# A change to a kernel

A Trainium2 kernel in raw Bass. Each change is traced through the code before it is run; then its result is given, and at the end why.

## The inputs

From the reference program:

~~~python
kernel_name = 'mk_decoder_postln_d2_seqx_r8_660d67'
~~~

The reference program's inputs, by name, type and shape:

~~~text
x: float32 [4, 256, 256]
ctx_512: float32 [4, 256, 64]
L0_attn_Wq: float32 [256, 256]
L0_attn_Wk: float32 [64, 256]
L0_attn_Wv: float32 [64, 256]
L0_attn_memory: float32 [64, 64]
L0_attn_memory_norm: float32 [64, 1]
L0_attn_memory_weight: float32 [1]
L0_xattn_Wq: float32 [64, 64]
L0_xattn_Wk: float32 [64, 64]
L0_xattn_gamma_raw: float32 []
L0_ffn_w_gate: float32 [256, 8]
L0_ffn_wi_0: float32 [8, 256, 128]
L0_ffn_wi_1: float32 [8, 256, 128]
L0_ffn_wo: float32 [8, 128, 256]
L1_attn_rms1_w: float32 [256]
L1_attn_rms2_w: float32 [256]
L1_attn_Wq: float32 [256, 1536]
L1_attn_Wk: float32 [256, 1536]
L1_attn_Wv: float32 [256, 3072]
L1_attn_Wa: float32 [256, 32]
L1_attn_Wb: float32 [256, 32]
L1_attn_Wg: float32 [256, 3072]
L1_attn_dt_bias: float32 [32]
L1_attn_A_log: float32 [32]
L1_attn_conv_q_w: float32 [1536, 4]
L1_attn_conv_k_w: float32 [1536, 4]
L1_attn_conv_v_w: float32 [3072, 4]
L1_attn_gnorm_w: float32 [96]
L1_attn_Wo: float32 [3072, 256]
L1_attn_W1: float32 [256, 704]
L1_attn_W3: float32 [256, 704]
L1_attn_W2: float32 [704, 256]
L1_xattn_Wq: float32 [256, 256]
L1_xattn_Wkv_expand: float32 [512, 64]
L1_xattn_Wout: float32 [256, 256]
L1_ffn_router_w: float32 [8, 256]
L1_ffn_shared_gate: float32 [176, 256]
L1_ffn_shared_up: float32 [176, 256]
L1_ffn_shared_down: float32 [256, 176]
L1_ffn_w_gate: float32 [8, 176, 256]
L1_ffn_w_up: float32 [8, 176, 256]
L1_ffn_w_down: float32 [8, 256, 176]
~~~

## The kernel

This version passes the check below. Parts that the changes do not touch are left out, as marked.

~~~python
import numpy as np
import concourse.bass as bass
from concourse import mybir
from contextlib import ExitStack
F32 = mybir.dt.float32
BF16 = mybir.dt.bfloat16
ALU = mybir.AluOpType
ACT = mybir.ActivationFunctionType
AX = mybir.AxisListType
P = 128
B, S, D = 4, 256, 256
N = B * S
NT = N // P
ST = S // P
DC = D // P
DCTX = 64
LN_EPS = 1e-5
class Steps:
    def __init__(self, eng, sem, passed):
        self.eng, self.sem, self.passed, self.base, self.k = eng, sem, passed, 0, 0
    def done(self, ins):
        ins.then_inc(self.sem, 1)
        self.k += 1
    def wait(self, alone=False, behind=0):
        self.eng.wait_ge(self.sem, self.base + self.k - behind)
        if alone:
            self.eng.sem_inc(self.passed, 1)
    def enter(self, i, per):
        self.before, self.per = self.base + self.k, per
# ... lines 30 to 33 left out
def build(nc, A, out, stages=6, start=0):
    ctx = ExitStack()
    with ctx:
        def sb(name, shape, dt=F32):
            return ctx.enter_context(nc.sbuf_tensor(name, shape, dt))
        def sem(name):
            return ctx.enter_context(nc.semaphore(name))
# ... lines 41 to 45 left out
        def wk(name, shape, dt=F32):
            n = int(np.prod(shape[1:]))
            words = -(-n // (2 if dt == BF16 else 1))
            words += words % 2
            ap = arena[0:shape[0], arena_at[0]:arena_at[0] + words]
            arena_at[0] += words
            assert arena_at[0] <= ARENA, (name, arena_at[0])
            ap = (ap.bitcast(BF16) if dt == BF16 else ap)[:, 0:n]
            dims = " ".join(f"d{i}" for i in range(1, len(shape)))
            return ap.rearrange(f"p ({dims}) -> p {dims}", **{f"d{i}": shape[i] for i in range(1, len(shape))})
        ps = ctx.enter_context(nc.psum_tensor("ps", [P, 8, 512], F32))
        bank = [ps[:, i, :] for i in range(8)]
# ... lines 58 to 60 left out
        res = sb("res", [P, NT, D])
        ident = sb("ident", [P, P])
        ident_bf = sb("ident_bf", [P, P], BF16)
        stats = sb("stats", [P, NT, 6])
        mv = sb("mv", [P, NT, 2])
        rstd = sb("rstd", [P, NT])
        dve_steps = sem("dve_steps")
        pool_steps = sem("pool_steps")
        act_steps = sem("act_steps")
        dve_passed = sem("dve_passed")
        pool_passed = sem("pool_passed")
        x_loaded = sem("x_loaded")
        consts_ready = sem("consts_ready")
        var_ready = sem("var_ready")
        rstd_ready = sem("rstd_ready")
        ln_done = sem("ln_done")
# ... lines 77 to 89 stand in the diff
            dve.tensor_scalar(rstd[:, :], mv[:, :, 1], LN_EPS, None, ALU.add).then_inc(var_ready, 1)
            dve.wait_ge(rstd_ready, layer)
            st.done(dve.reciprocal(rstd[:, :], rstd[:, :]))
            st.wait()
            for t in range(NT):
                dve.tensor_scalar(x_tok[:, t, :], res[:, t, :], mv[:, t, 0:1], rstd[:, t:t + 1],
                                  ALU.subtract, ALU.mult).then_inc(ln_done, 1)
        def rstd_act(act, layer):
            act.wait_ge(var_ready, layer)
            act.activation(rstd[:, :], rstd[:, :], ACT.Sqrt).then_inc(rstd_ready, 1)
        def transpose_x_pe(pe, layer):
            for half in range(2):
                for c in range(DC):
                    for j in range(4):
                        t = 4 * half + j
                        if c == 0:
                            pe.wait_ge(ln_done, NT * layer + t + 1)
# ... lines 107 to 109 left out
        def store_xT_act(act, turn, reorder):
            n = 0
            for half in range(2):
                for c in range(DC):
# ... lines 114 to 119 left out
                    act.activation(dst, src, ACT.Copy).then_inc(xT_ready, 1)
# ... lines 121 to 405 left out
        def attn0_act(act):
# ... lines 407 to 409 left out
            def store_q(t):
                act.wait_ge(a0_proj, PROJ[f"q{t}"])
                act.activation(a0_qtok[:, t, :], bank[6][:, 0:QW], ACT.Copy).then_inc(a0_act_stored, 1)
# ... lines 413 to 427 left out
            for n in range(2 * QC):
                act.wait_ge(a0_proj, PROJ[f"qA{n}"])
                act.activation(a0_qA[:, n % QC, (n // QC) * 512:(n // QC + 1) * 512], bank[1 + n][:, :], ACT.Copy)\
# ... lines 431 to 438 left out
            def queries(x):
# ... lines 440 to 442 left out
                act.activation(a0_qm[:, x % 2, :], bank[SB + q_slot[x] % TB][:, 0:S], ACT.Copy).then_inc(a0_probs, 1)
            def ctx_sigmoids():
                act.wait_ge(x1_loaded, 32)
                act.activation(x1_g[:, 1:2], x1_g[:, 0:1], ACT.Sigmoid).then_inc(x1_gamma, 1)
                act.wait_ge(x1_sim_ready, B)
                act.activation(x1_sig[:, :, :, :].rearrange("p b a n -> p (b a n)"),
                               x1_sim[:, :, :, :].rearrange("p b a n -> p (b a n)"), ACT.Sigmoid).then_inc(x1_sig_ready, 1)
            def adjacency_T(b):
                act.wait_ge(a0_scores_T, a_slot[b] + 1)
                act.wait_ge(x1_gamma, 2)
                act.activation(x1_sim[:, b, :, :].rearrange("p a n -> p (a n)"), bank[SB + a_slot[b] % TB][:, :],
                               ACT.Copy, scale=x1_g[:, 2:3]).then_inc(a0_probs, 1)
            for h in range(STEPS0):
                if h == 2:
                    ctx_sigmoids()
                for x in outputs_at(h):
# ... lines 459 to 461 left out
                    act.activation(a0_oT[:, :], bank[7][:, 0:S], ACT.Copy).then_inc(a0_oT_ready, 1)
# ... lines 463 to 469 left out
        def attn0_pool(pool):
# ... lines 471 to 477 left out
            st.done(pool.tensor_tensor(res[:, :, :], res[:, :, :], x_tok[:, :, :], ALU.add))
            st.wait()
            def add_adjacency(b):
                both, flat = x1_sim[:, b, :, :], "p a n -> p (a n)"
                pool.wait_ge(a0_probs, a_slot[b] + 1)
                pool.tensor_tensor(x1_sig[:, b, :, :].rearrange(flat), x1_sig[:, b, :, :].rearrange(flat),
                                   x1_g[:, 2:3].to_broadcast([P, ST * S]), ALU.mult).then_inc(x1_scaled, 1)
                pool.wait_ge(x1_scaled, b + 1)
                pool.tensor_tensor(both.rearrange(flat), both.rearrange(flat), x1_sig[:, b, :, :].rearrange(flat),
                                   ALU.add).then_inc(x1_summed, 1)
            sums = {x: b for b in range(B) for x in range(len(CHUNKS))
                    if last_head[x] + TLAG + 2 >= ADJ_STEP[b] + 1 and (x == 0 or last_head[x - 1] + TLAG + 2 < ADJ_STEP[b] + 1)}
            for x, (b, c, nh) in enumerate(CHUNKS):
# ... lines 491 to 493 left out
                for a in range(ST):
                    out_t = res[:, b * ST + a, :].rearrange("p (g n) -> p g n", g=NQ)\
                        [:, :, c * HC * DH:(c * HC + nh) * DH]
                    ins = pool.tensor_tensor(out_t, out_t, a0_o[:, x % 2, a * NQ:(a + 1) * NQ, 0:nh * DH], ALU.add)
                ins.then_inc(a0_o_added, 1)
        MH = DH + 1
        def attn0_dve(dve):
# ... lines 501 to 503 left out
            st.done(dve.tensor_scalar(a0_w[:, 2:3], a0_w[:, 1:2], 1.0, None, ALU.add))
# ... lines 505 to 507 left out
            st.done(dve.tensor_scalar(a0_w[:, 3:4], a0_w[:, 2:3], -1.0, 1.0, ALU.mult, ALU.add))
            def store_qk(b, at):
# ... lines 510 to 512 left out
                dve.tensor_copy(x1_qk[:, b % 2, :], bank[at][0:DCTX, :]).then_inc(x1_qk_ready, 1)
            def store_sim(b, at):
                dve.wait_ge(x1_scores, b + 1)
                dve.tensor_scalar(x1_sim[:, b, :, :].rearrange("p a n -> p (a n)"), bank[at][:, :], X1_SCALE, None,
# ... lines 517 to 528 left out
            def drop_top(n):
                top, src = top_of(n)
                if n % ROUNDS == ROUNDS - 1:
                    dve.sem_inc(x1_steps, 1)
# ... lines 533 to 549 left out
            def store_k(half):
                dve.wait_ge(a0_proj, PROJ[f"k0{half}"])
                for hl in range(HC):
                    ins = dve.tensor_scalar(a0_km[:, hl, half * 512:(half + 1) * 512], bank[half][:, :],
                                            a0_kscale[:, hl:hl + 1], a0_kone[:, hl:hl + 1], ALU.mult, ALU.add)
# ... lines 555 to 590 left out
            def elu():
                dve.wait_ge(a0_exp, 2)
                st.done(dve.tensor_scalar(a0_neg[:, :, :], a0_qA[:, :, :], 0.0, -1.0, ALU.max, ALU.add))
                st.wait()
                dve.tensor_tensor(a0_elu[:, :, :], a0_elu[:, :, :], a0_neg[:, :, :], ALU.add).then_inc(a0_elu_ready, 1)
            def memory_part(t):
# ... lines 597 to 602 left out
                dve.tensor_tensor(res[:, t, :].rearrange("p (g n) -> p g n", n=DKV), dots[:, :, 0:DKV],
                                  a0_den[:, t, :].unsqueeze(2).to_broadcast([P, NQ, DKV]), ALU.mult)\
                    .then_inc(a0_mem_read, 1)
            def norm(x):
# ... lines 607 to 614 left out
                dve.tensor_tensor(a0_o[:, x % 2, :, 0:nh * DH].rearrange("p a (h d) -> p a h d", d=DH),
                                  o[:, :, :, 0:DH],
                                  a0_ri[:, x % 2, :, 0:nh].unsqueeze(3).to_broadcast([P, ST * NQ, nh, DH]),
                                  ALU.mult).then_inc(a0_max, 1)
            for h in range(STEPS0):
# ... lines 620 to 643 left out
                if h == 3:
                    dve.wait_ge(x1_gamma, 1)
                    dve.tensor_scalar(x1_g[:, 2:3], x1_g[:, 1:2], 0.5, None, ALU.mult)
                    dve.tensor_scalar(x1_g[:, 3:4], x1_g[:, 1:2], -1.0, 2.0, ALU.mult, ALU.add).then_inc(x1_gamma, 1)
            dve.wait_ge(a0_o_added, len(CHUNKS))
        def xattn0_dve(dve):
            st_ = chains["dve"]
            dve.wait_ge(x1_summed, B)
            dve.wait_ge(ln_done, 2 * NT)
# ... lines 653 to 660 left out
        E, DFF = 8, 128
# ... lines 662 to 669 left out
        def choose_two_dve(dve):
# ... lines 671 to 681 left out
            dve.sem_inc(rt_shifted, 1)
# ... lines 683 to 729 left out
        def moe0_stream(sp):
            with sp.Fori(0, E // 2) as e2:
                for i in range(2):
# ... lines 733 to 738 left out
                    sp.dma_start(m2_wo[i][:, :].unsqueeze(1),
                                 A["m2_wo"].rearrange("e p n -> p e n")[:, bass.ds(e, 1), :]).then_inc(m2_w[i], 16)
        def moe0_pe(pe):
            pe.sem_inc(m2_down, 8)
# ... lines 743 to 749 left out
            with pe.Fori(0, E // 2) as e2:
                for i in range(2):
                    e = e2 * 2 + i
                    def up(half):
                        pe.wait_ge(m2_hidden, e * 2 + half + 1)
                        for j in range(2):
                            for c in range(DC):
                                ins = pe.matmul(bank[2 * half + j][:, :], m2_wi[j][i][:, c, :],
                                                x_T[:, c, half * 512:(half + 1) * 512],
                                                start=(c == 0), stop=(c == DC - 1))
                        ins.then_inc(m2_up, 1)
                    def down(half):
                        pe.wait_ge(m2_hidden, e * 2 + half + 3)
                        for pair in range(2):
                            pe.wait_ge(m2_added, e * 4 + half * 2 + pair + 1)
                            for j in range(2):
                                ins = pe.matmul(bank[4 + 2 * half + pair][:, j * D:(j + 1) * D],
                                                m2_hid[half][:, (2 * pair + j) * P:(2 * pair + j + 1) * P],
                                                m2_wo[i][:, :], start=True, stop=True)
                            ins.then_inc(m2_down, 1)
# ... lines 770 to 781 left out
        def moe0_dve(dve):
            st = chains["dve"]
            dve.sem_inc(m2_hidden, 2)
            dve.sem_inc(m2_added, 4)
# ... lines 786 to 807 left out
            dve.wait_ge(m2_added, E * 4 + 4)
        arena_at[0] = 0
        H, DK, DV = 32, 48, 96
        HG, CK, NC, NB = 4, 64, 4, 2
# ... lines 812 to 917 left out
        def at(name, i):
            n, per = nth[name]
            return i * per + n
        def after(eng, name, i):
            if 0 <= i < NI:
                eng.wait_ge(G[name], at(name, i))
# ... lines 924 to 942 left out
        def rms_act(act, time, src):
# ... lines 944 to 946 left out
            for t in range(NT):
                if time == 0:
                    act.wait_ge(ln_done, NT * GDN_AT + t + 1)
# ... lines 950 to 955 left out
            for half in range(2):
                for c in range(DC):
# ... lines 958 to 963 left out
                    act.activation(dst, src_, ACT.Copy, scale=g3_rms[:, time, c:c + 1]).then_inc(rms_T, 1)
        def rms_dve(dve, time, src):
            st = chains["dve"]
            dve.wait_ge(rms_sum, NT * (time + 1))
            dve.tensor_scalar(g3_ms[:, :], g3_ms[:, :], 1.0 / D, 1e-5, ALU.mult, ALU.add).then_inc(rms_ms, 1)
# ... lines 969 to 995 left out
        def gdn_stream(sp):
# ... lines 997 to 1005 left out
            sp.wait_ge(ln_done, NT * (GDN_AT + 1))
# ... lines 1007 to 1031 left out
        def gdn_pe(pe):
# ... lines 1033 to 1328 left out
            for n in range(2 * FC):
                ic, half = n // 2, n % 2
# ... lines 1331 to 1350 left out
        def gdn_act(act):
# ... lines 1352 to 1366 left out
            for s in range(NI + 2):
# ... lines 1368 to 1370 left out
                def spread(name, x, y, m, w):
# ... lines 1372 to 1374 left out
                    act.activation(y[:, m, :, :], p, ACT.Copy, scale=g3_cw[:, hg, w + m, CS - 1:CS]).then_inc(G[name], 1)
# ... lines 1376 to 1419 left out
                def evict(src, name, dst):
                    after(act, src, j)
                    p = bank[2] if src[0] == "d" else bank[3]
                    act.activation(dst.rearrange("p h v -> p (h v)"), p[:, 0:GV], ACT.Copy).then_inc(G[name], 1)
                def gate(c):
                    after(act, f"g{c}", j)
                    act.activation(gt[:, c * HG:(c + 1) * HG, :].rearrange("p h v -> p (h v)"),
                                   bank_of(f"g{c}", j)[:, 0:GV], ACT.Silu).then_inc(G[f"gs{c}"], 1)
# ... lines 1428 to 1434 left out
                def keys(x):
# ... lines 1436 to 1439 left out
                    act.activation(kd[i % 2][:, 8 * x:8 * x + 8, :].rearrange("p u d -> p (u d)"),
                                   bank_of(f"tkk{x}", i)[:, :], ACT.Copy).then_inc(G[f"kd{x}"], 1)
# ... lines 1442 to 1527 left out
        def gdn_pool(pool):
# ... lines 1529 to 1531 left out
            pool.tensor_copy(x_tok[:, :, :], res[:, :, :]).then_inc(x_moved, 1)
# ... lines 1533 to 1536 left out
            pool.sem_inc(g3_cleared, 1)
# ... lines 1538 to 1547 left out
            for s in range(NI + 2):
                i, j, k = s, s - 1, s - 2
                front, back, outp = i < NI, 0 <= j < NI, 0 <= k < NI
                def decay_state(c):
                    hg, bp = j // 2, j % 2
                    after(pool, "S0" if c == 1 else "Sa1", j)
                    pool.tensor_tensor(Sd[:, :, :, :], St[:, :, :, :],
                                       egB[:, :, NC * bp + c, 2 * hg:2 * hg + 2].unsqueeze(3)
                                       .to_broadcast([P, NB, 2, DV]), ALU.mult).then_inc(G[f"Sd{c}"], 1)
# ... lines 1557 to 1580 left out
                def scale_keys():
                    after(pool, "cc", i)
                    after(pool, "kd1", i)
                    pool.tensor_tensor(kd[i % 2][:, :, :], kd[i % 2][:, :, :],
                                       cd[:, :].unsqueeze(2).to_broadcast([P, U, KP]), ALU.mult).then_inc(G["kdc"], 1)
# ... lines 1586 to 1590 left out
                def pairs():
# ... lines 1592 to 1599 left out
                    pool.tensor_tensor(W_c[:, :, :], W_c[:, :, :], ident_blk[:, :].unsqueeze(1).to_broadcast([P, U, BLK]),
                                       ALU.add).then_inc(G["T1"], 1)
# ... lines 1602 to 1626 left out
        def gdn_dve(dve):
# ... lines 1628 to 1641 left out
            dve.tensor_scalar(g3_t2[:, :, :], g3_t2[:, :, :], 1.0, None, ALU.add).then_inc(t3_one, 1)
# ... lines 1643 to 1653 left out
            for s in range(NI + 2):
                i, j, k = s, s - 1, s - 2
                front, back, outp = i < NI, 0 <= j < NI, 0 <= k < NI
                def conv(name, x, y, w, m, tap):
                    after(dve, f"c{name}{m}{tap - 1}" if tap else f"x{name}{m}", i)
                    dve.scalar_tensor_tensor(y[:, m, :, :], x[:, m, :, tap:tap + S], g3_cw[:, i // 2, w + m, tap:tap + 1],
                                             y[:, m, :, :], ALU.mult, ALU.add).then_inc(G[f"c{name}{m}{tap}"], 1)
# ... lines 1661 to 1678 left out
                def key_factors():
# ... lines 1680 to 1693 left out
                    dve.tensor_tensor(by_chunk(cd[:, :]), by_chunk(cc[:, :]),
                                      tabs[:, 3, NC * bp:NC * bp + NC, HG * hg:HG * hg + HG], ALU.mult)\
                        .then_inc(G["cc"], 1)
                def query_factors():
                    after(dve, "sqq1", i)
                    after(dve, "ms", i - 2)
                    st_.done(dve.tensor_reduce(ssq[i % 2][:, :], sqq[:, :, :], AX.X, ALU.add))
                    st_.wait()
                    dve.tensor_scalar(ssq[i % 2][:, :], ssq[i % 2][:, :], 1e-6, 1e-5 * DK, ALU.add, ALU.mult)\
# ... lines 1703 to 1707 left out
                def mask(n):
                    after(dve, f"y{n}", j)
                    dve.tensor_tensor(Yc[:, :, :], bank[0][:, 0:U * 16].rearrange("p (u n) -> p u n", u=U),
                                      y_mask[:, n, :].unsqueeze(1).to_broadcast([P, U, 16]), ALU.mult)\
# ... lines 1712 to 1722 left out
                def values(c):
# ... lines 1724 to 1727 left out
                    dve.tensor_tensor(R[:, c * HG:(c + 1) * HG, :],
                                      bank_of(f"tv{c}", j)[:, 0:GV].rearrange("p (h v) -> p h v", h=HG),
                                      irk[:, c * HG:(c + 1) * HG].unsqueeze(2).to_broadcast([P, HG, DV]), ALU.mult)\
# ... lines 1731 to 1735 left out
                def growth(c):
                    hg, bp = j // 2, j % 2
                    return tabs[:, 2, NC * bp + c, HG * hg:HG * hg + HG].rearrange("p (m hh) -> p hh m", hh=2)\
                        .unsqueeze(3).to_broadcast([P, 2, 2, DV])
# ... lines 1740 to 1750 left out
                def add_state(c):
# ... lines 1752 to 1754 left out
                    dve.tensor_tensor(St[:, :, :, :].rearrange("p b m v -> p b (m v)"),
                                      Sd[:, :, :, :].rearrange("p b m v -> p b (m v)"), ps[:, 0:2, 0:2 * DV], ALU.add)\
                        .then_inc(G[f"Sa{c}"], 1)
                def add_output(c):
# ... lines 1759 to 1761 left out
                    dve.tensor_tensor(Xc, Xc, bank[3][:, 0:GV].rearrange("p (h v) -> p h v", h=HG), ALU.add)\
# ... lines 1763 to 1782 left out
                def add_result(x):
                    after(dve, f"ou{x}", k)
                    t = NC * (k % 2) + 2 * x
                    if k >= 2:
                        after(dve, f"res{x}", k - 2)
                    dst = res[:, t:t + 2, :].rearrange("p t n -> p (t n)")
                    dve.tensor_tensor(dst, dst, bank_of(f"ou{x}", k)[:, :], ALU.add).then_inc(G[f"res{x}"], 1)
# ... lines 1790 to 1880 left out
            rms_dve(dve, 1, res)
            dve.wait_ge(rms_tok, 2 * NT)
            for half in range(2):
                st_.done(dve.tensor_tensor(x_tok[:, 4 * half:4 * half + 4, :], x_tok[:, 4 * half:4 * half + 4, :],
                                           res[:, 4 * half:4 * half + 4, :], ALU.add))
            for n in range(2 * FC):
                ic, half = n // 2, n % 2
                w_ = min(P, FF - ic * P)
                dve.wait_ge(f3_silu, n + 1)
                dve.tensor_tensor(f3_hid[0:w_, ic, half * 512:(half + 1) * 512], f3_act[n % 2][0:w_, :],
                                  bank[2 * (n % 2) + 1][0:w_, :], ALU.mult).then_inc(f3_hidden, 1)
            st_.wait()
            for n in range(4):
                dve.wait_ge(f3_down, n + 1)
                ins = dve.tensor_tensor(res[:, 2 * n:2 * n + 2, :].rearrange("p t n -> p (t n)"), bank[4 + n][:, :],
                                        x_tok[:, 2 * n:2 * n + 2, :].rearrange("p t n -> p (t n)"), ALU.add)
            st_.done(ins)
            st_.wait()
        def constants3_pool(pool):
# ... lines 1900 to 1911 left out
            for b in range(NB):
# ... lines 1913 to 1929 left out
            pool.sem_inc(g3_masks, 1)
# ... lines 1931 to 2019 left out
        def xattn1_pe(pe):
# ... lines 2021 to 2036 left out
            def scores(h):
                b, c = CH4[h]
                for u in units4_of(h):
# ... lines 2040 to 2042 left out
                    pe.matmul(s_bank[:, 0:PW], ident_bf[:, :], causal_bf[:, :], start=True, stop=False)
# ... lines 2044 to 2059 left out
            def scores_T(group):
                for u in group:
                    pe.wait_ge(x4_probs, max(q4_slot[u // XG], t4_slot[u] - XTB) + 1)
                    t_bank = bank[XB + t4_slot[u] % XTB]
                    pe.matmul(t_bank[:, 0:PW], ident_bf[:, :], causalT_bf[:, :], start=True, stop=False)
# ... lines 2065 to 2121 left out
        def xattn1_act(act):
            act.wait_ge(x4_cleared, 1)
            for n in range(0, 4, 2):
                act.wait_ge(x4_proj, 8 + n + 1)
                act.activation(x4_vx[:, 2 * n:2 * n + 2, :, 0:XD],
                               bank[n][:, :].rearrange("p (t h d) -> p t h d", t=2, h=XH), ACT.Copy)\
                    .then_inc(x4_act_stored, 1)
            for n in range(0, 4, 2):
                act.wait_ge(x4_proj, 12 + n + 1)
                act.activation(x4_qtok[:, 2 * n:2 * n + 2, :].rearrange("p t (h d) -> p t h d", d=XR)[:, :, :, 0:XD],
                               bank[4 + n][:, :].rearrange("p (t h d) -> p t h d", t=2, d=XD), ACT.Copy)\
                    .then_inc(x4_act_stored, 1)
            for n in range(0, 8, 2):
                act.wait_ge(x4_proj, 16 + n + 1)
                act.activation(x4_qA[:, n % 4, n // 4 * 512:(n // 4 + 1) * 512], bank[n][:, :], ACT.Copy)\
                    .then_inc(x4_act_stored, 1)
            for h in range(STEPS4):
                for x in chunk4(h - XLAG - 2):
# ... lines 2140 to 2142 left out
                    act.activation(x4_oT[:, :], bank[7][:, 0:S], ACT.Copy).then_inc(x4_oT_ready, 1)
                for x in chunk4(h - 1):
# ... lines 2145 to 2147 left out
                    act.activation(x4_qm[:, x % 3, :], bank[XB + q4_slot[x] % XTB][:, 0:S], ACT.Copy)\
# ... lines 2149 to 2156 left out
            for n in range(4):
                act.wait_ge(x4_of_blocks, n + 1)
                act.activation(x4_of[:, n % 2, (n // 2) * 512:(n // 2 + 1) * 512]
                               .rearrange("p (k b t) -> p b k t", k=4, b=2),
                               bank[n][:, :].rearrange("p (b k t) -> p b k t", k=4, b=2), ACT.Copy)\
# ... lines 2162 to 2169 left out
        def xattn1_dve(dve):
# ... lines 2171 to 2193 left out
            def norm(x):
# ... lines 2195 to 2201 left out
                dve.tensor_tensor(x4_o[:, b * ST:(b + 1) * ST, XG * c:XG * c + XG, :], o[:, :, :, 0:XD],
                                  x4_ri[:, x % 2, :, :].unsqueeze(3).to_broadcast([P, ST, XG, XD]), ALU.mult)\
# ... lines 2204 to 2209 left out
            for n in range(4):
                dve.wait_ge(x4_result, n + 1)
                ins = dve.tensor_tensor(res[:, 2 * n:2 * n + 2, :].rearrange("p t n -> p (t n)"), bank[4 + n][:, :],
                                        x_tok[:, 2 * n:2 * n + 2, :].rearrange("p t n -> p (t n)"), ALU.add)
# ... lines 2214 to 2216 left out
        IW = 176
        IC = 2
        IP = IW // IC
        m5_router = sb("m5_router", [P, DC, E])
        m5_sh = sb("m5_sh", [P, 2, DC, IW])
        m5_shd = sb("m5_shd", [IP, IC, D])
        m5_words = 2 * 2 * DC * IW + 2 * IC * D + E * DC * IW + E * IC * D // 2
        arena_at[0] = ARENA - 2 * DC * FF - m5_words
        m5_stage = [wk(f"m5_stage{i}", [P, 2, DC, IW]) for i in range(2)]
        m5_staged = [wk(f"m5_staged{i}", [IP, IC, D]) for i in range(2)]
        m5_gu = wk("m5_gu", [P, E, 2 * DC * IW], BF16)
        m5_dn = wk("m5_dn", [IP, E, IC * D], BF16)
# ... lines 2229 to 2245 stand in the diff
        m5_logits = sem("m5_logits")
        m5_logits_read = sem("m5_logits_read")
        m5_s_up = sem("m5_s_up")
        m5_s_sig = sem("m5_s_sig")
        m5_s_hid = sem("m5_s_hid")
        m5_s_down = sem("m5_s_down")
        m5_s_added = sem("m5_s_added")
        m5_up = sem("m5_up")
        m5_ge = sem("m5_ge")
        m5_sg = sem("m5_sg")
        m5_ue = sem("m5_ue")
        m5_he = sem("m5_he")
        m5_down = sem("m5_down")
        m5_de = sem("m5_de")
        m5_mul = sem("m5_mul")
        m5_acc = sem("m5_acc")
        def moe1_sync(sp):
            for dst, src in ((m5_router[:, :, :], A["m5_routerT"].rearrange("(c p) n -> p c n", p=P)),
                             (m5_sh[:, 0, :, :], A["m5_sgT"].rearrange("(c p) n -> p c n", p=P)),
                             (m5_sh[:, 1, :, :], A["m5_suT"].rearrange("(c p) n -> p c n", p=P)),
                             (m5_shd[:, :, :], A["m5_sdT"].rearrange("(c p) n -> p c n", p=IP))):
                sp.dma_start(dst, src).then_inc(m5_loaded, 16)
        def moe1_stream(sp):
            with sp.Fori(0, E // 2) as e2:
                for i in range(2):
                    e = e2 * 2 + i
                    sp.wait_ge(m5_cast, e + 1)
                    for j, name in enumerate(("m5_wgT", "m5_wuT")):
                        sp.dma_start(m5_stage[i][:, j, :, :].unsqueeze(1),
                                     A[name].rearrange("e (c p) n -> p e c n", p=P)[:, bass.ds(e, 1), :, :])\
                            .then_inc(m5_arrived[i], 16)
                    sp.dma_start(m5_staged[i][:, :, :].unsqueeze(1),
                                 A["m5_wdT"].rearrange("e (c p) n -> p e c n", p=IP)[:, bass.ds(e, 1), :, :])\
                        .then_inc(m5_arrived[i], 16)
        def moe1_cast_pool(pool):
            pool.sem_inc(m5_cast, 2)
            with pool.Fori(0, E // 2) as e2:
                for i in range(2):
                    e = e2 * 2 + i
                    pool.wait_ge(m5_arrived[i], (e2 + 1) * 48)
                    pool.sem_inc(pool_passed, 1)
                    pool.tensor_copy(m5_gu[:, bass.ds(e, 1), :].rearrange("p a n -> p (a n)"),
                                     m5_stage[i][:, :, :, :].rearrange("p j c n -> p (j c n)"))
                    pool.tensor_copy(m5_dn[:, bass.ds(e, 1), :].rearrange("p a n -> p (a n)"),
                                     m5_staged[i][:, :, :].rearrange("p c n -> p (c n)")).then_inc(m5_cast, 1)
        def moe1_pe(pe):
            pe.wait_ge(m5_loaded, 64)
            for t in range(NT):
                for c in range(DC):
                    ins = pe.matmul(bank[4][:, t * E:(t + 1) * E], x_T[:, c, t * P:(t + 1) * P], m5_router[:, c, :],
                                    start=(c == 0), stop=(c == DC - 1))
            ins.then_inc(m5_logits, 1)
            for u in range(4):
                half, ic = u // 2, u % 2
                if u >= 2:
                    pe.wait_ge(m5_s_hid, u - 1)
                for j in range(2):
                    for c in range(DC):
                        ins = pe.matmul(bank[2 * (u % 2) + j][0:IP, :], m5_sh[:, j, c, ic * IP:(ic + 1) * IP],
                                        x_T[:, c, half * 512:(half + 1) * 512], start=(c == 0), stop=(c == DC - 1))
                ins.then_inc(m5_s_up, 1)
            pe.wait_ge(m5_logits_read, 1)
            for q in range(4):
                half = q // 2
                pe.wait_ge(m5_s_hid, 2 * half + 2)
                for j in range(2):
                    t = 2 * (q % 2) + j
                    for ic in range(IC):
# ... lines 2314 to 2346 stand in the diff
            for u in range(4):
                if u >= 2:
# ... lines 2349 to 2367 stand in the diff
            dve.tensor_copy(rt_logits[:, :, :].rearrange("p t e -> p (t e)"), bank[4][:, 0:NT * E])\
                .then_inc(m5_logits_read, 1)
            dve.wait_ge(m5_logits_read, 1)
# ... lines 2371 to 2378 stand in the diff
                dve.tensor_tensor(m5_hid[half][:, ic, :], m5_sig[u % 2][:, :], bank[2 * (u % 2) + 1][0:IP, :],
                                  ALU.mult).then_inc(m5_s_hid, 1)
            for q in range(4):
                dve.wait_ge(m5_s_down, q + 1)
                dve.scalar_tensor_tensor(res[:, 2 * q:2 * q + 2, :].rearrange("p t n -> p (t n)"),
# ... lines 2384 to 2418 stand in the diff
            st.wait()
            pool.affine_select(ident[:, :], ident[:, :], pattern=[[-1, P]], compare_op=ALU.not_equal, fill=1.0,
                               base=0, channel_multiplier=1).then_inc(consts_ready, 1)
            st.done(pool.memset(a0_kscale[:, :], SCALE0))
            st.done(pool.memset(a0_kone[:, :], 0.0))
            st.wait()
            for g in range(NQ):
                r = slice(GR * g, GR * g + GR)
# ... lines 2427 to 2436 left out
            pool.sem_inc(a0_masks, 1)
        def constants4_pool(pool):
# ... lines 2439 to 2453 left out
            st.done(pool.tensor_copy(ident_bf[:, :], ident[:, :]))
# ... lines 2455 to 2457 left out
            for at in (0, S):
                st.done(pool.tensor_copy(causal_bf[:, at:at + P], causal_f[:, 0, :]))
                st.done(pool.tensor_copy(causalT_bf[:, at:at + P], causal_f[:, 1, :]))
            st.wait()
            pool.sem_inc(x4_causal, 1)
        causal_f = sb("causal_f", [P, 2, P])
        out_sent = sem("out_sent")
        block = ctx.enter_context(nc.Block())
        none = lambda eng: None
        LAYERS = [
            (attn0_sync, none, attn0_pe, attn0_act, attn0_dve, attn0_pool),
            (none, none, none, none, xattn0_dve, none),
# ... lines 2470 to 2476 stand in the diff
        def _(sp):
            sp.dma_start(x_tok[:, :, :], A["x"].rearrange("b (h p) d -> p (b h) d", p=P)).then_inc(x_loaded, 16)
            sp.dma_start(ctx_T[:, :], A["ctx_T"]).then_inc(x_loaded, 16)
            for layer in LAYERS:
                layer[0](sp)
# ... lines 2482 to 2489 stand in the diff
        @block.gpsimd
        def _(pool):
            chains["pool"] = Steps(pool, pool_steps, pool_passed)
            constants_pool(pool)
            constants4_pool(pool)
            constants3_pool(pool)
            for n, layer in enumerate(LAYERS):
                layer[5](pool)
# ... lines 2498 to 2500 left out
        def _(act):
            for n, layer in enumerate(LAYERS):
# ... lines 2503 to 2508 left out
                layer[3](act)
                if n == GDN_AT:
                    x4_keys_act(act, 0)
                rstd_act(act, n + 1)
        @block.vector
        def _(dve):
            chains["dve"] = Steps(dve, dve_steps, dve_passed)
            dve.wait_ge(x_loaded, 32)
# ... lines 2517 to 2523 stand in the diff
            for n, layer in enumerate(LAYERS):
                if n == GDN_AT + 1:
                    x4_keys_pe(pe)
                if n not in NO_XT:
                    turn = n - sum(m < n for m in NO_XT)
                    transpose_x_pe(pe, n)
                    if n == GDN_AT + 1:
                        x4_values_pe(pe)
                    pe.wait_ge(xT_ready, 4 * (turn + 1))
                layer[2](pe)
def layouts(inputs):
# ... lines 2535 to 2537 left out
    for at, name in ((0, "k"), (2, "q")):
        w_, cw_ = a["L1_attn_W" + name].reshape(D, 8, 2, 2, 48), a[f"L1_attn_conv_{name}_w"].reshape(8, 2, 2, 48, 4)
        for hh in range(2):
            kqv[:, :, at:at + 2, 64 * hh:64 * hh + 48] = w_[:, :, :, hh, :].transpose(1, 0, 2, 3)
            cw[:, at:at + 2, 64 * hh:64 * hh + 48, :] = cw_[:, :, hh, :, :]
# ... lines 2543 to 2588 left out
~~~

## The check

Each version is built for the chip and then run in the instruction-level simulator with its race detector on. The run must end, and the outputs must be finite and agree with the reference within bounds. A version can fail by a data race, a semaphore race, a deadlock, NaN or inf, wrong values, a read of memory that it has not written, or a refusal by the build. The simulator fills memory that was never written with NaN and refuses most reads of bytes that still belong to an earlier tile.

## Change 1, to the kernel above

~~~diff
--- before.py
+++ after.py
@@ -77,13 +77,13 @@
         xT_blocks = sem("xT_blocks")
         xT_ready = sem("xT_ready")
         chains = {}
-        def layer_norm_dve(dve, layer):
+        def layer_norm_dve(dve, layer, first=0):
             st = chains["dve"]
-            for t in range(NT):
+            for t in range(first, NT):
                 ins = dve.bn_stats(stats[:, t, :], res[:, t, :])
             st.done(ins)
             st.wait()
-            for t in range(NT):
+            for t in range(first, NT):
                 ins = dve.bn_aggr(mv[:, t, :], stats[:, t, :])
             st.done(ins)
             st.wait()
@@ -2229,17 +2229,20 @@
         m5_end, arena_at[0] = arena_at[0], 0
         assert m5_end <= ARENA - 2 * DC * FF
         m5_xT = wk("m5_xT", [P, DC, N], BF16)
-        m5_comb = wk("m5_comb", [P, NT, E])
         m5_comb_bf = wk("m5_comb_bf", [P, NT, E], BF16)
         m5_sig = [wk(f"m5_sig{i}", [IP, 512]) for i in range(2)]
         m5_hid = [wk(f"m5_hid{i}", [IP, IC, 512]) for i in range(2)]
         m5_geb = [wk(f"m5_geb{i}", [IP, 512], BF16) for i in range(2)]
-        m5_ueb = [wk(f"m5_ueb{i}", [IP, 512], BF16) for i in range(2)]
-        m5_sgb = [wk(f"m5_sgb{i}", [IP, 512], BF16) for i in range(2)]
+        m5_ueb = [wk(f"m5_ueb{i}", [IP, 512], BF16) for i in range(3)]
+        m5_sgb = [wk(f"m5_sgb{i}", [IP, 512], BF16) for i in range(3)]
         m5_heb = [wk(f"m5_heb{i}", [IP, IC, 512], BF16) for i in range(2)]
         m5_deb = [wk(f"m5_deb{i}", [P, 2, D], BF16) for i in range(4)]
         m5_prod = [wk(f"m5_prod{i}", [P, 2, D], BF16) for i in range(4)]
+        M5_LAG, M5_PARTS = 3, 4 * E
+        def m5_part(n):
+            return n // (2 * E), n % (2 * E) // 2, n % 2
         m5_loaded = sem("m5_loaded")
+        m5_sum = sem("m5_sum")
         m5_arrived = [sem(f"m5_arrived{i}") for i in range(2)]
         m5_cast = sem("m5_cast")
         m5_xT_ready = sem("m5_xT_ready")
@@ -2314,33 +2317,50 @@
                         ins = pe.matmul(bank[4 + q][:, j * D:(j + 1) * D], m5_hid[half][:, ic, t * P:(t + 1) * P],
                                         m5_shd[:, ic, :], start=(ic == 0), stop=(ic == IC - 1))
                 ins.then_inc(m5_s_down, 1)
-            pe.wait_ge(m5_s_added, 4)
             pe.wait_ge(m5_cast, E + 2)
             pe.wait_ge(m5_xT_ready, 1)
-            pe.sem_inc(m5_down, 4)
-            with pe.Fori(0, E) as e:
-                for u in range(4):
-                    half, ic = u // 2, u % 2
-                    pe.wait_ge(m5_he, e * 4 + u + 1)
-                    for j in range(2):
-                        for c in range(DC):
-                            ins = pe.matmul(bank[2 * (u % 2) + j][0:IP, :],
-                                            m5_gu[:, bass.ds(e, 1), (j * DC + c) * IW + ic * IP:
-                                                  (j * DC + c) * IW + (ic + 1) * IP].rearrange("p a n -> p (a n)"),
-                                            m5_xT[:, c, half * 512:(half + 1) * 512],
-                                            start=(c == 0), stop=(c == DC - 1))
-                    ins.then_inc(m5_up, 1)
-                for q in range(4):
-                    half = q // 2
-                    pe.wait_ge(m5_he, e * 4 + 2 * half + 4)
-                    pe.wait_ge(m5_de, e * 4 + q + 1)
-                    for j in range(2):
-                        t = 2 * (q % 2) + j
-                        for ic in range(IC):
-                            ins = pe.matmul(bank[4 + q][:, j * D:(j + 1) * D], m5_heb[half][:, ic, t * P:(t + 1) * P],
-                                            m5_dn[:, bass.ds(e, 1), ic * D:(ic + 1) * D]
-                                            .rearrange("p a n -> p (a n)"), start=(ic == 0), stop=(ic == IC - 1))
-                    ins.then_inc(m5_down, 1)
+            def up(n):
+                half, e, ic = m5_part(n)
+                if n >= 2:
+                    pe.wait_ge(m5_ge, n - 1)
+                    pe.wait_ge(m5_ue, n - 1)
+                else:
+                    pe.wait_ge(m5_s_hid, n + 3)
+                for j in range(2):
+                    for c in range(DC):
+                        at = (j * DC + c) * IW + ic * IP
+                        ins = pe.matmul(bank[2 * (n % 2) + j][0:IP, :], m5_gu[:, e, at:at + IP],
+                                        m5_xT[:, c, half * 512:(half + 1) * 512], start=(c == 0), stop=(c == DC - 1))
+                ins.then_inc(m5_up, 1)
+            def down(n):
+                half, e, q = m5_part(n)
+                pe.wait_ge(m5_he, n // 2 * 2 + 2)
+                if n >= 2:
+                    pe.wait_ge(m5_de, n - 1)
+                else:
+                    pe.wait_ge(m5_s_added, n + 1)
+                for j in range(2):
+                    t = 2 * q + j
+                    for ic in range(IC):
+                        ins = pe.matmul(bank[4 + q][:, j * D:(j + 1) * D], m5_heb[e % 2][:, ic, t * P:(t + 1) * P],
+                                        m5_dn[:, e, ic * D:(ic + 1) * D], start=(ic == 0), stop=(ic == IC - 1))
+                ins.then_inc(m5_down, 1)
+            def accumulate(n):
+                half, e, q = m5_part(n)
+                pe.wait_ge(m5_mul, n + 1)
+                if n == 0:
+                    pe.wait_ge(m5_s_added, 4)
+                if half and e == 0:
+                    pe.wait_ge(m5_sum, q + 1)
+                pe.matmul(bank[6 + q][:, :], ident_bf[:, :], m5_prod[n % 4][:, :, :].rearrange("p a n -> p (a n)"),
+                          start=(e == 0), stop=(e == E - 1)).then_inc(m5_acc, 1)
+            for s in range(M5_PARTS + M5_LAG + 3):
+                if s < M5_PARTS:
+                    up(s)
+                if 0 <= s - M5_LAG < M5_PARTS:
+                    down(s - M5_LAG)
+                if 0 <= s - M5_LAG - 3:
+                    accumulate(s - M5_LAG - 3)
         def moe1_act(act):
             act.activation(m5_xT[:, :, :], x_T[:, :, :], ACT.Copy).then_inc(m5_xT_ready, 1)
             exp_logits_act(act, rt_time["moe1"])
@@ -2349,19 +2369,26 @@
                     act.wait_ge(m5_s_hid, u - 1)
                 act.wait_ge(m5_s_up, u + 1)
                 act.activation(m5_sig[u % 2][:, :], bank[2 * (u % 2)][0:IP, :], ACT.Sigmoid).then_inc(m5_s_sig, 1)
-            act.sem_inc(m5_de, 4)
-            with act.Fori(0, E) as e:
-                for u in range(4):
-                    act.wait_ge(m5_up, e * 4 + u + 1)
-                    act.activation(m5_geb[u % 2][:, :], bank[2 * (u % 2)][0:IP, :], ACT.Copy).then_inc(m5_ge, 1)
-                    act.wait_ge(m5_he, e * 4 + u + 1)
-                    act.wait_ge(m5_ge, e * 4 + u + 1)
-                    act.activation(m5_sgb[u % 2][:, :], m5_geb[u % 2][:, :], ACT.Sigmoid).then_inc(m5_sg, 1)
-                for q in range(4):
-                    act.wait_ge(m5_mul, e * 4 + q + 1)
-                    act.wait_ge(m5_down, e * 4 + q + 5)
-                    act.activation(m5_deb[q][:, :, :].rearrange("p a n -> p (a n)"), bank[4 + q][:, :], ACT.Copy)\
-                        .then_inc(m5_de, 1)
+            def gate(n):
+                act.wait_ge(m5_up, n + 1)
+                if n >= 2:
+                    act.wait_ge(m5_sg, n - 1)
+                act.activation(m5_geb[n % 2][:, :], bank[2 * (n % 2)][0:IP, :], ACT.Copy).then_inc(m5_ge, 1)
+                if n >= 3:
+                    act.wait_ge(m5_he, n - 2)
+                act.wait_ge(m5_ge, n + 1)
+                act.activation(m5_sgb[n % 3][:, :], m5_geb[n % 2][:, :], ACT.Sigmoid).then_inc(m5_sg, 1)
+            def evict(n):
+                act.wait_ge(m5_down, n + 1)
+                if n >= 4:
+                    act.wait_ge(m5_mul, n - 3)
+                act.activation(m5_deb[n % 4][:, :, :].rearrange("p a n -> p (a n)"), bank[4 + n % 2][:, :], ACT.Copy)\
+                    .then_inc(m5_de, 1)
+            for s in range(M5_PARTS + M5_LAG):
+                if s < M5_PARTS:
+                    gate(s)
+                if s >= M5_LAG:
+                    evict(s - M5_LAG)
         def moe1_dve(dve):
             st = chains["dve"]
             dve.wait_ge(m5_logits, 1)
@@ -2371,8 +2398,6 @@
             choose_two_dve(dve)
             weights_dve(dve, rt_time["moe1"], chosen_only=False)
             st.done(dve.tensor_copy(m5_comb_bf[:, :, :], rt_w[:, :, :]))
-            st.wait()
-            st.done(dve.tensor_copy(m5_comb[:, :, :], m5_comb_bf[:, :, :]))
             for u in range(4):
                 half, ic = u // 2, u % 2
                 dve.wait_ge(m5_s_sig, u + 1)
@@ -2384,35 +2409,57 @@
                                          x_tok[:, 2 * q:2 * q + 2, :].rearrange("p t n -> p (t n)"), 2.0,
                                          bank[4 + q][:, :], ALU.mult, ALU.add).then_inc(m5_s_added, 1)
             st.wait()
-            dve.sem_inc(m5_he, 2)
-            dve.sem_inc(m5_mul, 4)
-            with dve.Fori(0, E) as e:
-                for u in range(4):
-                    half, ic = u // 2, u % 2
-                    dve.wait_ge(m5_up, e * 4 + u + 1)
-                    dve.tensor_copy(m5_ueb[u % 2][:, :], bank[2 * (u % 2) + 1][0:IP, :]).then_inc(m5_ue, 1)
-                    dve.wait_ge(m5_down, e * 4 + half * 2 + 2)
-                    dve.wait_ge(m5_sg, e * 4 + u + 1)
-                    dve.wait_ge(m5_ue, e * 4 + u + 1)
-                    dve.tensor_tensor(m5_heb[half][:, ic, :], m5_sgb[u % 2][:, :], m5_ueb[u % 2][:, :], ALU.mult)\
-                        .then_inc(m5_he, 1)
-                for q in range(4):
-                    dve.wait_ge(m5_acc, e * 4 + q + 1)
-                    dve.wait_ge(m5_de, e * 4 + q + 5)
-                    for j in range(2):
-                        ins = dve.tensor_scalar(m5_prod[q][:, j, :], m5_deb[q][:, j, :],
-                                                m5_comb[:, 2 * q + j, bass.ds(e, 1)], None, ALU.mult)
-                    ins.then_inc(m5_mul, 1)
-            dve.wait_ge(m5_acc, E * 4 + 4)
-        def moe1_pool(pool):
-            pool.wait_ge(m5_s_added, 4)
-            pool.sem_inc(m5_acc, 4)
-            with pool.Fori(0, E) as e:
-                for q in range(4):
-                    pool.wait_ge(m5_acc, e * 4 + q + 1)
-                    pool.wait_ge(m5_mul, e * 4 + q + 5)
-                    pool.tensor_tensor(res[:, 2 * q:2 * q + 2, :], res[:, 2 * q:2 * q + 2, :], m5_prod[q][:, :, :],
-                                       ALU.add).then_inc(m5_acc, 1)
+            def store_up(n):
+                dve.wait_ge(m5_up, n + 1)
+                if n >= 3:
+                    dve.wait_ge(m5_he, n - 2)
+                dve.tensor_copy(m5_ueb[n % 3][:, :], bank[2 * (n % 2) + 1][0:IP, :]).then_inc(m5_ue, 1)
+            def hidden(n):
+                half, e, ic = m5_part(n)
+                if n >= 4:
+                    dve.wait_ge(m5_down, n // 2 * 2 - 2)
+                dve.wait_ge(m5_sg, n + 1)
+                dve.wait_ge(m5_ue, n + 1)
+                dve.tensor_tensor(m5_heb[e % 2][:, ic, :], m5_sgb[n % 3][:, :], m5_ueb[n % 3][:, :], ALU.mult)\
+                    .then_inc(m5_he, 1)
+            def weigh(n):
+                half, e, q = m5_part(n)
+                t = 4 * half + 2 * q
+                dve.wait_ge(m5_de, n + 1)
+                if n >= 4:
+                    dve.wait_ge(m5_acc, n - 3)
+                dve.tensor_tensor(m5_prod[n % 4][:, :, :], m5_deb[n % 4][:, :, :],
+                                  m5_comb_bf[:, t:t + 2, e:e + 1].to_broadcast([P, 2, D]), ALU.mult)\
+                    .then_inc(m5_mul, 1)
+            def add_experts(half):
+                for q in range(2):
+                    t = 4 * half + 2 * q
+                    dve.wait_ge(m5_acc, 2 * E * half + 2 * E - 1 + q)
+                    dve.tensor_tensor(res[:, t:t + 2, :].rearrange("p t n -> p (t n)"), bank[6 + q][:, :],
+                                      res[:, t:t + 2, :].rearrange("p t n -> p (t n)"), ALU.add).then_inc(m5_sum, 1)
+            FIRST = 2 * E + M5_LAG + 4
+            for s in range(M5_PARTS + M5_LAG + 1):
+                if s < M5_PARTS:
+                    store_up(s)
+                if 1 <= s <= M5_PARTS:
+                    hidden(s - 1)
+                if s >= M5_LAG + 1:
+                    weigh(s - M5_LAG - 1)
+                if s == FIRST:
+                    add_experts(0)
+                if FIRST < s <= FIRST + NT // 2:
+                    t = s - FIRST - 1
+                    dve.wait_ge(m5_sum, t // 2 + 1)
+                    ins = dve.bn_stats(stats[:, t, :], res[:, t, :])
+                if s == FIRST + NT // 2:
+                    st.done(ins)
+                if s == FIRST + NT // 2 + 1:
+                    st.wait()
+                    for t in range(NT // 2):
+                        ins = dve.bn_aggr(mv[:, t, :], stats[:, t, :])
+                    st.done(ins)
+            add_experts(1)
+            dve.wait_ge(m5_sum, 4)
         def constants_pool(pool):
             st = chains["pool"]
             st.done(pool.memset(ident[:, :], 0.0))
@@ -2470,7 +2517,7 @@
             (moe0_sync, moe0_stream, moe0_pe, moe0_act, moe0_dve, none),
             (gdn_sync, gdn_stream, gdn_pe, gdn_act, gdn_dve, gdn_pool),
             (xattn1_sync, none, xattn1_pe, xattn1_act, xattn1_dve, xattn1_pool),
-            (moe1_sync, none, moe1_pe, moe1_act, moe1_dve, moe1_pool),
+            (moe1_sync, none, moe1_pe, moe1_act, moe1_dve, none),
         ][start:stages]
         rt_time = {"moe1": 1 + (start <= 2)}
         @block.sync
@@ -2482,8 +2529,8 @@
             for layer in LAYERS:
                 layer[1](sp)
             moe1_stream(sp)
-            sp.wait_ge(ln_done, NT * (len(LAYERS) + 1))
             for b in range(B):
+                sp.wait_ge(ln_done, NT * len(LAYERS) + NC * (b // NB + 1))
                 r = slice(CK * (b % NB), CK * (b % NB) + CK)
                 sp.dma_start(out[b].rearrange("(c t) d -> t c d", t=CK), x_tok[r, b // NB * NC:(b // NB + 1) * NC, :])                    .then_inc(out_sent, 16)
             sp.wait_ge(out_sent, 16 * B)
@@ -2517,7 +2564,7 @@
             dve.sem_inc(ln_done, NT)
             for n, layer in enumerate(LAYERS):
                 layer[4](dve)
-                layer_norm_dve(dve, n + 1)
+                layer_norm_dve(dve, n + 1, first=NT // 2 if layer[4] is moe1_dve else 0)
         @block.tensor
         def _(pe):
             pe.wait_ge(consts_ready, 1)
~~~

### Trace

1. The hunks in order, facts only.
 - `layer_norm_dve` gains `first`, which sets the start of the `bn_stats` and `bn_aggr` loops.
 - Arena: `m5_comb` goes, `m5_ueb` and `m5_sgb` go from 2 to 3 buffers, and `M5_LAG, M5_PARTS = 3, 4 * E`, `m5_part` and the semaphore `m5_sum` arrive.
 - `moe1_pe`: the `Fori` is replaced by an unrolled pipeline of `up`, `down`, `accumulate`. Banks are 0-3 for up, 4-5 for down, 6-7 for the sum over experts.
 - `moe1_act`: `gate` and `evict`, unrolled.
 - `moe1_dve`: the copy to `m5_comb` is removed; `store_up`, `hidden`, `weigh`, `add_experts` come in, plus early statistics for tiles 0-3.
 - `moe1_pool` is removed and the table takes `none`.
 - The output DMAs wait per half on `ln_done`, and the last layer norm starts at tile 4.

2. Constants. `E, DFF = 8, 128` gives `M5_PARTS` = 32. `m5_part(n)` gives half = n // 16, expert = n % 16 // 2, and last index n % 2. Part 0 is (0,0,0), part 15 is (0,7,1), part 16 is (1,0,0), part 31 is (1,7,1).

3. Are banks 0-3 free at each `up`? `up(0)` waits `m5_s_hid` 3 and `up(1)` waits 4, so shared units 2 and 3 have been read. Later, `up(n)` waits `m5_ge` and `m5_ue` at n - 1, which are gate n-2 and store_up n-2, the last readers of the same bank pair. For n = 20 both are 19. The weights are covered by `pe.wait_ge(m5_cast, E + 2)`, the 2 seeded plus 8 casts. Nothing is open here.

4. Are banks 4-5 and `m5_heb` safe? `down(n)` waits `m5_he` at n // 2 * 2 + 2, both columns of the pair; `down(18)` waits 20. Banks: `m5_de` n - 1 is evict n-2, and parts 0 and 1 wait `m5_s_added` 1 and 2. On the writing side `hidden(n)` waits `m5_down` n // 2 * 2 - 2; `hidden(4)` waits 2, the two downs of pair 0, which read buffer 0. The two groups of a bank run one after the other; the Trainium skill says `first_mm` clears bits and not data, so the finished first half stays.

5. ACT and the buffers. `gate(n)` waits `m5_sg` n - 1 before reusing `m5_geb[n % 2]`, and `m5_he` n - 2 before `m5_sgb[n % 3]`, whose reader was hidden n-3. `evict(n)` waits `m5_mul` n - 3 for `m5_deb[n % 4]`. `store_up` waits `m5_he` n - 2 for `m5_ueb[n % 3]`, and `weigh` waits `m5_acc` n - 3 for `m5_prod[n % 4]`. Each count names the reader of the previous holder.

6. `m5_comb_bf` is now read by `weigh`. The removed `st.wait()` stood before the copy to float32. The copy into `m5_comb_bf` is counted by `st.done`, and the remaining `st.wait()` after the shared sums covers it before the pipeline. The operand `[P, 2, 1]` broadcast to `[P, 2, D]` is an ordinary step-0 read.

7. Does `add_experts` read `res` before the shared sums land in it? Those writes increment only `m5_s_added`. `accumulate(0)` waits `m5_s_added` 4, and `add_experts(0)` waits `m5_acc` 15, so the order passes through PE. Counts: q = 0 waits 15, part 14, the last in bank 6; q = 1 waits 16, part 15. Second half: 31 and 32. These fit.

8. Now the interleaving of the three queues. Do the new waits on `m5_sum` form a cycle? On PE, step s issues `up(s)`, `down(s-3)`, `accumulate(s-6)`, in that order. So `accumulate(16)` lies in step 22. There half = 1 and e = 0, so `pe.wait_ge(m5_sum, q + 1)` waits for 1. `up(23)` comes in step 23, behind that wait.

9. The only increments of `m5_sum` are those of `add_experts`. On DVE it is called at `if s == FIRST`, with `FIRST = 2 * E + M5_LAG + 4` = 16 + 3 + 4 = 23. Step 23 of DVE runs `store_up(23)`, `hidden(22)`, `weigh(19)`, then `add_experts(0)`.

10. `store_up(23)` begins with `dve.wait_ge(m5_up, 24)`. `m5_up` rises once per `up`, so 24 needs `up(23)`. That stands on PE behind `accumulate(16)`, which waits for `m5_sum` 1, which stands on DVE behind `store_up(23)`. The cycle is PE to DVE to PE.

11. Could either queue pass its wait? The Trainium skill on TensorE says matmuls start and complete in program order and only LDWEIGHTS may be pulled ahead; `up(23)`'s increment sits on its matmul, after a blocked wait. VectorE is strict FIFO. No other increment of `m5_up` exists, and no seed: the old `sem_inc` lines are gone. ACT cannot help: it stops at `gate(23)`, also waiting `m5_up` 24.

12. Is everything before that point reachable? At PE step 21, `up(21)` needs ge and ue 20, `down(18)` needs he 20 (DVE step 20) and de 17 (ACT step 19), and `accumulate(15)` needs mul 16 (DVE step 19). At step 22, `up(22)` needs 21 and `down(19)` needs de 18 (evict 17, ACT step 20). All are met, and DVE step 22 ends with `weigh(18)`, needing evict 18 at ACT step 21. So PE parks at `accumulate(16)` and DVE at `store_up(23)`, on every schedule.

13. The rest, briefly. The early statistics wait `m5_sum` t // 2 + 1 for t = 0..3, aggregate at step 28, and `first` = 4 does the others. `ln_done` starts at 8 and six layers take it to 56; the outputs wait 52 and 56, which match tiles 0-3 and 4-7. Nothing faulty is seen there, though the run does not get so far.

14. Weighing: the buffer, bank and count checks hold, with no earlier race found. One fault stands and it is certain: the first half's sum is placed one step too late on DVE relative to PE's step 22. The forecast is that the simulation stops with PE, ACT and DVE waiting on each other.

Verdict before the run: it deadlocks (chance of passing: 3 in 100).

### Result

The version deadlocked.

~~~text
DeadlockException: Deadlock detected!
simulate(): machine quiescent with 7 timeline(s) still parked — deadlock:
  Core 0: DVE waits for PE, PE waits for DVE.
  The program has branches, so an instruction said to be still to come may never run.
  Core 0: DVE is stuck at I-8266 (EventSemaphore, just before kernel.py:2416): m5_up (Sem222) is 23 and must be >= 24. PE I-26239 (Matmult, kernel.py:2332) would add 1, but comes 5 instructions after I-26233, where PE is stuck; 8 more instructions would add to it.
  Core 0: PE is stuck at I-26233 (Matmult, kernel.py:2355): m5_sum (Sem210) is 0 and must be >= 1. DVE I-8276 (TensorTensor, kernel.py:2438) would add 1, but comes 6 instructions after I-8266, where DVE is stuck; 3 more instructions would add to it.
  Core 0: PL is stuck at I-26405 (EventSemaphore, just after kernel.py:2169): barrier_Pool_Activation_PE_DVE_SP_gather (Sem96) is 0 and must be >= 4. SP I-26402 (Drain, just after kernel.py:2535) would add 1, but comes 5 instructions after I-202, where SP is stuck; 3 more instructions would add to it.
  Core 0: SP is stuck at I-202 (DMACopy, kernel.py:2535): ln_done (Sem109) is 48 and must be >= 52. DVE I-8407 (TensorScalarPtr, kernel.py:95) would add 1, but comes 86 instructions after I-8266, where DVE is stuck; 7 more instructions would add to it.
  Core 0: ACT is stuck at I-3993 (EventSemaphore, just before kernel.py:2376): m5_up (Sem222) is 23 and must be >= 24. PE I-26239 (Matmult, kernel.py:2332) would add 1, but comes 5 instructions after I-26233, where PE is stuck; 8 more instructions would add to it.
~~~

## Trying a fix

Steps 8 to 10 found it: DVE at `m5_up` 23 of 24 is `store_up(23)`, PE at `m5_sum` 0 of 1 is `accumulate(16)`. `add_experts(0)` must precede `store_up(23)`; step 22 suits, since `accumulate(15)` lies in PE step 21.

~~~diff
--- before.py
+++ after.py
@@ -2438,5 +2438,5 @@
                     dve.tensor_tensor(res[:, t:t + 2, :].rearrange("p t n -> p (t n)"), bank[6 + q][:, :],
                                       res[:, t:t + 2, :].rearrange("p t n -> p (t n)"), ALU.add).then_inc(m5_sum, 1)
-            FIRST = 2 * E + M5_LAG + 4
+            FIRST = 2 * E + M5_LAG + 3
             for s in range(M5_PARTS + M5_LAG + 1):
                 if s < M5_PARTS:
~~~

With `FIRST` 22, DVE waits for `m5_acc` 15 and 16 after `weigh(18)`. PE reaches them in steps 20 and 21, needing only `m5_mul` 16 from DVE step 19, so `accumulate(16)` is released before `up(23)`. Statistics move to steps 23 to 26 and aggregation to 27, still inside the loop and behind `m5_sum`. The remaining risk is a fault in the second half or the last norm, which the deadlock hid. Chance of passing: 91 in 100.

The patched version passed the check.

The pass confirms that step 22 is early enough and that the hidden second half is clean; the patched version was not run on a chip. It cures the fault, and gives up one step of slack before DVE waits for `m5_acc` 16. "must precede `store_up(23)`" is too strong: issuing `accumulate(16)` behind `up(23)` on PE would also do. "needing only `m5_mul` 16" is false: `down(18)`, ahead of `accumulate(15)`, needs `m5_he` 20 from DVE step 20.

## Why change 1 failed

The rule comes from the code's queue order: an increment issued behind a wait comes only once that wait is met, so two waits on two engines, each needing an increment behind the other, are never met. Before the change Pool added the experts into `res` itself, so PE had no `m5_sum` wait in its queue. A chip would hang too: the Trainium skill's page on debugging hangs names unsatisfiable semaphore waits as a cause.

The trace in hindsight. The forecast of a deadlock was right. Steps 8 to 10 decided it, and step 11's stop of ACT at `gate(23)` is in the message too. The first result settles step 12, that everything up to the park is reachable, and `ln_done` at 48 fits step 13's count before the last layer norm. The buffer, bank and count checks of steps 3 to 7 beyond that point were not reached in that run; the patched version ran through them and passed.

To carry over. When a looped kernel is unrolled into a skewed pipeline with a hand-back between engines, write out each engine's step for the waiting instruction and for the increment. Then check that neither the increment nor anything ahead of it in its queue needs, directly or through another engine, something issued behind that wait.
